# A change to a kernel

A Trainium2 kernel in raw Bass. Each change is traced through the code before it is run; then its result is given, and at the end why.

## The inputs

From the reference program:

~~~python
kernel_name = 'mk_conv_preact_d2_conv_nhwc192_r2_d35baf'
~~~

The reference program's inputs, by name, type and shape:

~~~text
x: float32 [2, 128, 128, 96]
L0_conv_w_qkv: float32 [1, 1, 96, 288]
L0_conv_b_qkv: float32 [288]
L0_conv_w_dw: float32 [3, 3, 1, 288]
L0_conv_b_dw: float32 [288]
L0_conv_temperature: float32 [1, 4, 1, 1]
L0_conv_w_out: float32 [1, 1, 96, 96]
L0_conv_b_out: float32 [96]
~~~

## The kernel

This version passes the check below. Parts that the changes do not touch are left out, as marked.

~~~python
from contextlib import ExitStack
import concourse.bass as bass
from concourse import mybir
ALU = mybir.AluOpType
ACT = mybir.ActivationFunctionType
X = mybir.AxisListType.X
F32 = mybir.dt.float32
F16 = mybir.dt.float16
BF16 = mybir.dt.bfloat16
I32 = mybir.dt.int32
U32 = mybir.dt.uint32
P = 128
B, H, W, C = 2, 128, 128, 96
# ... lines 14 to 16 left out
GN = 32
GC = C // GN
TAPS = [(dy, dx) for dy in range(3) for dx in range(3)]
WSCALE = 1024.0
# ... lines 21 to 23 left out
KK = 9
MR = MC * KK
HM, WM = W - 2, C - 2
# ... lines 27 to 34 left out
CW = 5 * CK
# ... lines 36 to 40 left out
SLAB = 16
# ... lines 42 to 55 left out
        last = nc.vector.bn_stats(stats[:, g, bass.ds(q, 1), :].rearrange("p a s -> p (a s)"),
                                  img[:, bass.ds(row, QROWS), GC * g:GC * g + GC])
    return last
def group_stats_local(nc, c, stats, part, dev):
    parts = stats[:, :, 0:NQ, :].rearrange("p g q (e s) -> p g (q e) s", s=3)
    m, v = parts[:, :, :, 1], parts[:, :, :, 2]
    c.then_wait(nc.vector.tensor_reduce(part[:, 0, :], m, X, ALU.add))
    nc.vector.tensor_reduce(part[:, 1, :], v, X, ALU.add)
    c.then_wait(nc.vector.tensor_scalar(part[:, 0, :], part[:, 0, :], 0.5 / NQ, None, ALU.mult))
    c.then_wait(nc.vector.tensor_tensor(dev[:], m, part[:, 0, :].unsqueeze(2).to_broadcast([P, GN, 2 * NQ]),
                                        ALU.subtract))
    c.then_wait(nc.vector.tensor_tensor(dev[:], dev[:], dev[:], ALU.mult))
    c.then_wait(nc.vector.tensor_reduce(part[:, 2, :], dev[:], X, ALU.add))
    c.then_wait(nc.vector.scalar_tensor_tensor(part[:, 1, :], part[:, 2, :], float(QROWS * GC // 2),
                                               part[:, 1, :], ALU.mult, ALU.add))
    c.then_wait(nc.vector.tensor_scalar(part[:, 1, :], part[:, 1, :], 1.0 / (H * GC), None, ALU.mult))
def group_stats(nc, dve, c, stats, dev, part, ps, mom, ready, summed, rooted):
    group_stats_local(nc, c, stats, part, dev)
    c.then_wait(nc.vector.tensor_copy(part[:, 3, :], part[:, 0, :]))
# ... lines 75 to 77 left out
    c.then_wait(nc.vector.tensor_tensor(part[:, 0, :], part[:, 0, :], mom[:, 0, :], ALU.subtract))
    c.then_wait(nc.vector.tensor_tensor(part[:, 0, :], part[:, 0, :], part[:, 0, :], ALU.mult))
    c.then_wait(nc.vector.tensor_tensor(part[:, 1, :], part[:, 1, :], part[:, 0, :], ALU.add))
# ... lines 81 to 83 left out
def group_stats_sums(nc, pe, k, part, ps, ready, summed):
    for step, line in ((0, 3), (1, 1)):
        pe.wait_ge(ready, step + 1)
        nc.tensor.matmul(ps[:, step, :], k["mean_ones"][:, :], part[:, line, :], start=True,
# ... lines 88 to 91 left out
def channel_moments(nc, dve, c, k, part, mom, mom_c, ps, ps_col, sems):
    group_stats(nc, dve, c, k["stats"], k["dev"], part, ps, mom, sems["stat_ready"], sems["stat_summed"],
                sems["stat_rooted"])
    c.then_wait(nc.vector.tensor_copy(mom_c[0:1].rearrange("p m (g j) -> p m g j", j=GC),
                                      mom[0:1].unsqueeze(3).to_broadcast([1, 2, GN, GC])))
    dve.sem_inc(sems["mom_row"], 1)
    dve.wait_ge(sems["mom_col"], 1)
    nc.vector.tensor_scalar(k["mom_t"][:, 0:1], ps_col[0:C, 0:1], -1.0, None, ALU.mult)
    c.then_wait(nc.vector.tensor_copy(k["mom_t"][:, 1:2], ps_col[0:C, 1:2]))
    dve.sem_inc(sems["mom_col"], 1)
def channel_moments_sums(nc, pe, k, part, mom_c, ps, ps_col, sems):
    group_stats_sums(nc, pe, k, part, ps, sems["stat_ready"], sems["stat_summed"])
    pe.wait_ge(sems["mom_row"], 1)
    for j in range(2):
        last = nc.tensor.matmul(ps_col[0:C, j:j + 1], mom_c[0:1, j, :], k["ident"][0:1, 0:1], start=True, stop=True)
    last.then_inc(sems["mom_col"], 1)
# ... lines 108 to 111 left out
def stack_rest(eng, hi, lo, wc, sem):
    by_dx = lambda t, lines, dx: t[lines].rearrange("p (a b) o -> p a b o", b=3)[:, :, dx, :]
    for dx in range(3):
        for dst, src in ((wc[32 * dx:32 * dx + 32], by_dx(hi, slice(64, C), dx)),
                         (wc[C + dx:C + dx + 1], by_dx(hi, slice(C, CV), dx)),
                         (wc[C + 3 + dx:C + 4 + dx], by_dx(lo, slice(C, CV), dx))):
            eng.dma_start(dst, src).then_inc(sem, 16)
def prepare(nc, k, ins, x, img, att_sems):
    BLOCK = 4 * C
    with ExitStack() as ctx:
        sb = lambda n, s, d: ctx.enter_context(nc.sbuf_tensor(n, s, d))
# ... lines 123 to 126 left out
        dw = sb("dw", [KK + 1, 3 * C], F32)
        dw_qk = sb("dw_qk", [KK + 1, 2 * C], F32)
# ... lines 129 to 133 left out
        half_dw = sb("half_dw", [C, 3, KK + 1], F32)
# ... lines 135 to 142 left out
        part = sb("p_part", [P, 4, GN], F32)
        mom = sb("p_mom", [P, 2, GN], F32)
        mom_c = sb("p_mom_c", [1, 2, C], F32)
# ... lines 146 to 149 left out
        zeroed, made, rounded, turned, dve_own, split, stacked, stacked_c, lined, moved, diag_a, folded = (
# ... lines 151 to 155 left out
        dw_t = ps_t[0:C, 3 * CV:3 * CV + 3 * (KK + 1)].rearrange("p (b t) -> p b t", b=3)
# ... lines 157 to 180 left out
        def _(pool):
            nc.gpsimd.memset(k["ident"][:, :], 0.0).then_inc(zeroed, 1)
            pool.wait_ge(zeroed, 1)
            nc.gpsimd.affine_select(k["ident"][:, :], k["ident"][:, :], [[-1, P]], ALU.not_equal, 1.0,
# ... lines 185 to 194 left out
            tap = lambda u: half_dw[:, :, u:KK:3]
# ... lines 196 to 202 left out
            nc.gpsimd.tensor_tensor(diag_w[:, 1], k["ident"][0:C, 0:C].unsqueeze(1).to_broadcast([C, 12, C]),
# ... lines 204 to 207 left out
            for i, op in ((1, ALU.add), (2, ALU.subtract)):
                at = 3 * i + 1
                nc.gpsimd.tensor_tensor(v_bias[:, at:at + 1], v_bias[:, at:at + 1], half_dw[:, 2, KK:KK + 1], op
# ... lines 211 to 221 left out
            for j in range(6):
                h, g = divmod(j, 3)
                at = (slice(None), slice(4 * g, 4 * g + 4), slice(C * h, C * h + C))
                pool.wait_ge(rounded, j + 1)
# ... lines 226 to 229 left out
            nc.gpsimd.memset(k["zeros"][:, :], 0.0)
# ... lines 231 to 239 left out
            nc.gpsimd.affine_select(k["same_block"][:, :], k["same_block"][:, :], [[-MC, KK], [0, MC]],
# ... lines 241 to 248 left out
            nc.gpsimd.affine_select(k["same_block"][:, :], k["same_block"][:, :], [[MC, KK], [0, MC]],
                                    ALU.is_ge, 0.0, base=MC - 1, channel_multiplier=-1)
        @block.vector
        def _(dve):
# ... lines 253 to 257 left out
            channel_moments(nc, dve, c, k, part, mom, mom_c, sums, ps_col, att_sems)
        @block.scalar
        def _(act):
            act.dma_start(w_aug[0:C, :], ins["w_qkv"].rearrange("a b c o -> (a b c) o")).then_inc(weights_in, 16)
            act.dma_start(w_aug[C:CV, :], ins["b_qkv"].rearrange("(a o) -> a o", a=1)).then_inc(weights_in, 16)
            act.dma_start(dw[0:KK, :], ins["w_dw"].rearrange("a b c o -> (a b c) o")).then_inc(weights_in, 16)
            act.dma_start(dw[KK:KK + 1, :], ins["b_dw"].rearrange("(a o) -> a o", a=1)).then_inc(weights_in, 16)
# ... lines 265 to 268 left out
            for i in range(2):
                nc.scalar.activation(of_half(b_mid[:, i, :]), by_half(b_row[:, 0:2 * C]), ACT.Copy,
                                     scale=(0.5 - i) * WSCALE)
            act.wait_ge(turned, 1)
            nc.scalar.activation(half_dw[:], dw_t, ACT.Copy, scale=0.5 * WSCALE)
            nc.scalar.activation(k["w_v"][:, :], ps_t[0:C, 2 * CV:3 * CV], ACT.Copy)
            for i, u in ((0, 0), (3, 2)):
                nc.scalar.activation(taps[:, :, 3 * i:3 * i + 3], dw_t[:, 0:2, u:KK:3], ACT.Copy, scale=WSCALE)
                nc.scalar.activation(k["taps_v"][:, 3 * i:3 * i + 3], dw_t[:, 2, u:KK:3], ACT.Copy, scale=WSCALE)
# ... lines 278 to 280 left out
            for t in range(12):
                last = nc.scalar.activation(diag_w[:, 0, t, :], k["ident"][0:C, 0:C], ACT.Identity,
                                            scale=taps[:, 0, t:t + 1])
                if t % 4 == 3:
                    last.then_inc(diag_a, 1)
            for j in range(6):
# ... lines 287 to 291 left out
                nc.scalar.activation(w_32[at], product, ACT.Copy).then_inc(rounded, 1)
            act.wait_ge(split, 6)
            stack_rest(act, wqk_hi, wqk_lo, k["wc"], stacked_c)
            group_stats_root(nc, act, k, sums, mom, att_sems["stat_summed"], att_sems["stat_rooted"])
        @block.tensor
        def _(pe):
            pe.wait_ge(zeroed, IDENT)
            pe.wait_ge(made, 1)
            rows = lambda n: k["ident"][0:n, 0:n]
# ... lines 301 to 303 left out
            for h in range(3):
                of = dw[:, 2 * C:3 * C] if h == 2 else dw_qk[:, C * h:C * h + C]
                last = nc.tensor.transpose(dw_t[:, h, :], of, rows(KK + 1))
            last.then_inc(turned, 1)
            pe.wait_ge(made, 2)
            for j in range(6):
# ... lines 310 to 314 left out
                last = nc.tensor.matmul(ps_w[j][0:CV, 0:BLOCK], w_t[:, h, :],
                                        diag_w[:, h, 4 * g:4 * g + 4, :].rearrange("p t o -> p (t o)"), start=True,
                                        stop=(g != 1), skip_group_check=True)
                if g == 1:
                    for i in range(2):
                        last = nc.tensor.matmul(ps_w[j][0:CV, 3 * C * i:3 * C * i + C], last_c[:, :],
                                                b_mid[:, i, C * h:C * h + C], start=False, stop=True,
                                                skip_group_check=True)
                last.then_inc(folded, 1)
            channel_moments_sums(nc, pe, k, part, mom_c, sums, ps_col, att_sems)
ATT_SEMS = ("stat_ready", "stat_summed", "stat_rooted", "a_dve", "padded", "ones_in", "turned", "normed", "v0_made",
            "v_made", "hi_done", "lo_done", "mom_row", "mom_col", "conv_done", "s_made", "t_made", "d_made", "y_made",
# ... lines 327 to 330 left out
def attention(nc, b, k, x, img, v_dram, x1_rows, x1_out, sems):
# ... lines 332 to 342 left out
    with ExitStack() as ctx:
        sb = lambda n, s, d: ctx.enter_context(nc.sbuf_tensor(f"{n}{b}", s, d))
# ... lines 345 to 351 left out
        part = sb("part", [P, GN], F32)
# ... lines 353 to 374 left out
        (stat_ready, stat_summed, stat_rooted, dve_own, padded, ones_in, turned, normed, v0_made, v_made, hi_done,
         lo_done, mom_row, mom_col, conv_done, s_made, t_made, d_made, y_made, qk_hi, qk_lo, gram_done, gram_out, att,
# ... lines 377 to 391 left out
        taps_of = lambda bank: bank[:, 0:3 * C].rearrange("p (t o) -> p t o", o=C)
        tail_of = lambda bank: bank[:, 3 * C:4 * C]
# ... lines 394 to 397 left out
        def _(sp):
# ... lines 399 to 405 left out
            def spread(u):
# ... lines 407 to 411 left out
                for dx in range(3):
                    sp.dma_start(flat(xc, u)[32 * dx:32 * dx + 32, 0:SLOT - dx], lo(2, dx)).then_inc(done, 16)
# ... lines 414 to 453 left out
        def _(pool):
# ... lines 455 to 460 left out
            def v_terms(u, which):
# ... lines 462 to 470 left out
                for i, (p_, q_, op) in enumerate(V_TERMS):
# ... lines 472 to 497 left out
        def _(dve):
            c = Count(dve, dve_own)
            dve.wait_ge(padded, 1)
            def first_terms():
                dve.wait_ge(normed, 2)
                out = vt[:, 0].rearrange("p (j i) x -> p i j x", i=4)
                for i, (p_, q_, op) in enumerate(V_TERMS):
# ... lines 505 to 531 left out
            def constants(u):
                plane_i, plane_f = k["plane_i"], k["plane_f"]
                if u == 2:
                    nc.vector.tensor_scalar(k["minus_ident"][:, :], k["ident"][:, :], -1.0, None, ALU.mult)
                elif u == 3:
                    nc.vector.tensor_copy(k["ident16"][:, :], k["ident"][:, :])
                elif u == 4:
                    nc.vector.tensor_copy(k["iota"][:, :], k["iota_i"][:, :])
                    nc.vector.tensor_copy(k["group_base"][:, :], plane_i[:, :])
                    nc.vector.tensor_reduce(k["own"][:, :], k["ident"][0:MR, 0:MR].rearrange("p (j d) -> p d j", d=MC),
# ... lines 542 to 547 left out
                elif u == 6:
                    nc.vector.tensor_scalar(k["group_base"][:, :], k["group_base"][:, :], plane_f[:, :], float(PLANE),
                                            ALU.subtract, ALU.mult)
                    for half_ in range(2):
                        last = nc.vector.tensor_scalar(k["own_block"][:, half_, :], k["iota"][:, 0:KK], -float(half_),
                                                       plane_f[:, :], ALU.add, ALU.is_equal)
                    c.then_wait(last)
                elif u == 7:
                    for s in range(KK):
# ... lines 557 to 559 left out
                elif u == 8:
                    nc.vector.tensor_scalar(k["first_part"][:, :], k["second_block"][:, :], -1.0, 1.0 / MC, ALU.mult,
                                            ALU.add)
                    nc.vector.tensor_scalar(k["iota_less"][:, :], k["iota"][:, 0:KK], -float(MC), None, ALU.add)
# ... lines 564 to 589 left out
            c.then_wait(nc.vector.tensor_tensor(diag[:], g_sum[:], k["ident"][0:C, 0:C].unsqueeze(1)
# ... lines 591 to 616 left out
            for r, i in enumerate(LINES):
# ... lines 618 to 661 left out
            def pivot_sum():
                c.then_wait(nc.vector.tensor_tensor(part[:, :], stat(0)[:, :, 0, 1], stat(0)[:, :, 1, 1], ALU.add))
# ... lines 664 to 667 left out
            def share(n, first, steps, j):
                i = n - first
                if 0 <= i < steps:
                    groups = range(GN * i // steps, GN * (i + 1) // steps)
# ... lines 672 to 674 left out
                    if i == steps - 1:
# ... lines 676 to 702 left out
        def _(act):
            def high(u):
# ... lines 705 to 711 left out
                nc.scalar.activation(xa[0:C, u % SLOTS, :, 1:W + 1], vt[:, u % 2], ACT.Identity, scale=mom_t[:, 1:2]
# ... lines 713 to 740 left out
            def lay_out(t):
                i, d = divmod(t, 3)
                by = k["taps_v"][:, t:t + 1]
                for to, of in ((k["wv_u"][:, t, 0:C], slice(0, C)), (k["wv_u"][:, t, C:WV], slice(0, WV - C)),
                               (k["wv_c"][:, i, 32 * d:32 * d + 32], slice(64, C))):
                    nc.scalar.activation(to, k["w_v"][:, of], ACT.Identity, scale=by)
# ... lines 747 to 781 left out
            for r, i in enumerate(LINES):
# ... lines 783 to 787 left out
            for n in range(UNITS):
# ... lines 789 to 791 left out
                nc.scalar.activation(side[:, n % 2, :, 0:C2], ps[n % 2][:, 1, 0:2 * C2].rearrange("p (j r) -> p j r", j=2), ACT.Copy, scale=1.0 / WSCALE
                                     ).then_inc(o_s, 1)
        @block.tensor
        def _(pe):
# ... lines 796 to 799 left out
            def turn(u):
# ... lines 801 to 805 left out
                for r in range(3 if u == UNITS - 1 else 4):
                    last = nc.tensor.transpose(ps_w[0:C, u % 2, r * W:r * W + W], img[:, 4 * u + 1 + r, :],
                                               k["ident"][:, :])
                last.then_inc(turned, 1)
            def conv(out, u, slot, j, lines, wa, wb, wc, ready=None):
                for i in lines:
# ... lines 812 to 815 left out
                    for dx in range(3):
                        mm(xa[:, slot, 4 * j + i, dx:dx + W], wa[:, 3 * i + dx, :], dx == 0, False)
                        mm(xb[:, slot, 4 * j + i, dx:dx + W], wb[:, 3 * i + dx, :], False, False)
# ... lines 819 to 824 left out
            def add_zeros(bank, n):
                for _ in range(n):
                    nc.tensor.matmul(bank[:, 0:2 * C2], k["zeros"][:, 0:P], k["zeros"][:, 0:2 * C2], start=True, stop=True)
            def conv_qk(n):
                bank = ps[n % 2]
                out = lambda i: bank[:, PLACE[i][0], C2 * PLACE[i][1]:C2 * PLACE[i][1] + C2]
# ... lines 831 to 834 left out
            def grams(n):
                pe.wait_ge(qk_lo, n + 1)
                for r in range(2):
                    for h in range(2):
                        v = qk[:, n % 4, r, :].rearrange("p (a o) -> p a o", a=2)[:, :, C * h:C * h + C]
                        last = nc.tensor.matmul(ps_g[0:C, C2 * h:C2 * h + C2], qk[:, n % 4, r, C * h:C * h + C], v,
                                                start=False, stop=False, skip_group_check=True)
                last.then_inc(gram_done, 1)
            rows_in(0)
            nc.tensor.transpose(ps_w[0:C, 1, 0:W], img[:, 0, :], k["ident"][:, :]).then_inc(turned, 1)
            turn(0)
            nc.tensor.matmul(ps_g[0:C, 0:2 * C2], k["zeros"][:, 0:C], k["zeros"][:, 0:2 * C2], start=True,
                             stop=False, skip_group_check=True)
# ... lines 848 to 850 left out
            for _ in range(12):
                nc.tensor.matmul(ps_g[0:C, 0:2 * C2], k["zeros"][:, 0:C], k["zeros"][:, 0:2 * C2], start=False,
                                 stop=False, skip_group_check=True)
# ... lines 854 to 865 left out
            nc.tensor.matmul(ps_g[0:C, 0:2 * C2], k["zeros"][:, 0:C], k["zeros"][:, 0:2 * C2], start=False,
                             stop=True, skip_group_check=True).then_inc(gram_done, 1)
# ... lines 868 to 870 left out
            for h in range(2):
                last = nc.tensor.transpose(ps[0][0:C, 0, C * h:C * h + C], gram[:, h, C:C2], k["ident"][0:C, 0:C])
# ... lines 873 to 875 left out
            for h in range(2):
                last = nc.tensor.transpose(ps[1][0:C, 0, C * h:C * h + C], g_sum[:, h, :], k["ident"][0:C, 0:C])
# ... lines 878 to 885 left out
            for i in LINES:
                for dx in range(3):
                    for bank, first in ((wide[i], 0), (rest[i], 32)):
                        nc.tensor.matmul(bank[:, C * dx:C * dx + C], k["wv_u"][:, 3 * i + dx, first:first + P], mix[:, :],
# ... lines 890 to 907 left out
            for n in range(1, UNITS):
# ... lines 909 to 917 left out
                if n == 17:
                    pe.wait_ge(pivot_in, 1)
                    nc.tensor.matmul(ps_s[:, 0, :], k["mean_ones"][:, :], part[:, :], start=True, stop=True
# ... lines 921 to 924 left out
def motif_grams(nc, b, k, img, x_after, f_dram, x1_rows, x1_out, att_sems, sems):
# ... lines 926 to 938 left out
    with ExitStack() as ctx:
        sb = lambda n, s, d: ctx.enter_context(nc.sbuf_tensor(f"{n}{b}", s, d))
# ... lines 941 to 950 left out
        part = sb("m_part", [P, 4, GN], F32)
# ... lines 952 to 960 left out
        sel = g_half[0:MG, 2, 0:6 * KK].rearrange("p (v j) -> p v j", j=KK)
        block_picks = sb("block_picks", [MG, 3, KK], F32)
        both = sb("both", [P, 2, 3, KK], F32)
        bank = [ctx.enter_context(nc.psum_tensor(f"ps_m{j}_{b}", [P, 512], F32)) for j in range(8)]
        acc, ps_hi, ps_lo = bank[0:4], bank[4:6], bank[6:8]
        ps_s, ps_t, ps_a = bank[7], bank[4:7], bank[0:2]
# ... lines 967 to 986 left out
        def _(sp):
            if b + 1 < B:
                for s_ in att_sems.values():
# ... lines 990 to 1023 left out
        def _(act):
            act.wait_ge(ready, 2)
            nc.scalar.activation(mom[:, 1, :], part[:, 1, :], ACT.Sqrt, bias=k["eps"][:, 0:1]).then_inc(rooted, 1)
# ... lines 1027 to 1035 left out
            def out(u):
                act.wait_ge(turn_hi, u + 1)
                for q, col in places(u):
                    if q >= 2:
                        act.wait_ge(chunk_done, q - 1)
                    last = nc.scalar.activation(columns(turned_hi[q % 2], col), six(ps_hi[u % 2]), ACT.Copy)
                last.then_inc(out_hi, 1)
# ... lines 1043 to 1049 left out
            for j in (0, 2):
                act.wait_ge(chunk_done, C // CHUNK + j // 2)
                nc.scalar.activation(g_half[:, 4 * j:4 * j + 4, :], acc[j][0:CW, 0:4 * CW]
# ... lines 1053 to 1061 left out
        def _(pe):
# ... lines 1063 to 1067 left out
            for j in range(4):
                nc.tensor.matmul(acc[j][:, 0:4 * CW], k["zeros"][:, 0:P], k["zeros"][:, 0:4 * CW], start=True,
                                 stop=False, skip_group_check=True)
            for _ in range(10):
                nc.tensor.matmul(acc[3][:, 0:4 * CW], k["zeros"][:, 0:P], k["zeros"][:, 0:4 * CW], start=False,
                                 stop=False, skip_group_check=True)
# ... lines 1074 to 1094 left out
            def gram(m, groups=range(MG)):
# ... lines 1096 to 1100 left out
                for g in groups:
                    a = (g * COLS + at) * CK
                    for t in (turned_hi[s], turned_lo[s]):
                        last = nc.tensor.matmul(acc[g // 4][:, CW * (g % 4):CW * (g % 4) + CW],
                                                turned_hi[s][0:HM, a:a + P], t[0:HM, a:a + CW], start=False, stop=False,
                                                skip_group_check=True)
# ... lines 1107 to 1109 left out
            def last_column():
                pe.wait_ge(out_hi, UNITS)
                pe.wait_ge(out_lo, UNITS)
                for j in range(3):
                    nc.tensor.matmul(ps_t[j][0:MR, 0:PER * MR], k["zeros"][:, 0:MR], k["zeros"][:, 0:PER * MR],
                                     start=True, stop=False, skip_group_check=True)
                for g in range(MG):
                    a = (g * COLS + WM - 1 - (C - CHUNK)) * CK
                    out = ps_t[g // PER][0:MR, (g % PER) * MR:(g % PER) * MR + MR]
                    for t in (turned_hi[1], turned_lo[1]):
                        nc.tensor.matmul(out.rearrange("r (p i j) -> r p i j", i=3, j=3), t[0:HM, a:a + MR],
                                         turned_hi[1][0:HM, a:a + MR].rearrange("x (j i p) -> x p i j", i=3, j=3),
                                         start=False, stop=False, skip_group_check=True)
# ... lines 1123 to 1132 left out
            for g in range(MG):
                if g in (0, 8):
                    pe.wait_ge(gram_out if g == 0 else gram_out2, 2)
                for j in range(3):
                    last = nc.tensor.matmul(ps_t[g // PER][0:MR, (g % PER) * MR:(g % PER) * MR + MR],
                                            g_half[:, g, CK * j:CK * j + MR], k["order3"][:, j, :],
                                            start=False, stop=(j == 2), skip_group_check=True)
# ... lines 1140 to 1150 left out
            nc.tensor.matmul(ps_a[0][0:MR, 0:MG * MC], k["ident"][0:MR, 0:MR],
# ... lines 1152 to 1156 left out
            nc.tensor.transpose(ps_a[1][0:MG, 0:MR], mn[:, :], k["ident"][0:MR, 0:MR]).then_inc(post_pe, 1)
            pe.wait_ge(picks, 1)
            nc.tensor.matmul(ps_s[:, 0:3 * KK], k["group_planes"][:, :],
# ... lines 1160 to 1162 left out
        def _(dve):
# ... lines 1164 to 1167 left out
            c.then_wait(nc.vector.tensor_scalar(part[:, 0, :], sums()[:, 0, :], 24.0 * per, None, ALU.mult))
            c.then_wait(nc.vector.tensor_tensor(part[:, 2, :], part[:, 0, :], part[:, 0, :], ALU.mult))
            c.then_wait(nc.vector.scalar_tensor_tensor(part[:, 1, :], sums()[:, 1, :], per, part[:, 2, :], ALU.mult,
                                                       ALU.subtract))
            dve.sem_inc(ready, 1)
            nc.vector.tensor_tensor(mom[:, 0, :], part[:, 0, :], k["pivot"][:, :], ALU.add)
# ... lines 1174 to 1194 left out
            def out(u):
                dve.wait_ge(turn_lo, u + 1)
                for q, col in places(u):
                    if q >= 2:
                        dve.wait_ge(chunk_done, q - 1)
                    last = nc.vector.tensor_scalar(columns(turned_lo[q % 2], col), six(ps_lo[u % 2]), 2.0, None,
                                                   ALU.mult)
                last.then_inc(out_lo, 1)
# ... lines 1203 to 1231 left out
                                                   img[:, SUM_ROWS * t + lo:SUM_ROWS * t + hi, :],
                                                   gain[:, g, :].unsqueeze(1).to_broadcast([P, hi - lo, C]), ALU.mult)
                c.then_wait(last)
                v = x_sum[:, q % 2, at:at + SUM_ROWS, :]
                nc.vector.tensor_tensor(v, v, mean_c[:, :].unsqueeze(1).to_broadcast([P, SUM_ROWS, C]), ALU.add
                                        ).then_inc(sum_done, 1)
            if b == 0:
                dve.wait_ge(x1_out, 16 * NQ)
            norm_half(0)
            norm_half(1)
            low_first(0)
            low_first(1)
            norm(1)
            if b > 0:
                own_gains()
            for u in range(UNITS):
                if u % NORM_EVERY == 0 and u // NORM_EVERY + 2 < PIECES:
                    norm(u // NORM_EVERY + 2)
                out(u)
                next_share(u)
                if b > 0 and u >= SUM_FIRST and (u - SUM_FIRST) % 2 == 0:
                    sum_rows((u - SUM_FIRST) // 2)
            for j in (1, 3):
                dve.wait_ge(chunk_done, C // CHUNK + j // 2)
                nc.vector.tensor_copy(g_half[:, 4 * j:4 * j + 4, :], acc[j][0:CW, 0:4 * CW]
                                      .rearrange("p (g r) -> p g r", r=CW)).then_inc(gram_out2 if j == 3 else gram_out, 1)
            for j in range(3):
                n = min(PER, MG - PER * j)
                third = slice(PER * j, PER * j + n)
                dve.wait_ge(post_pe, 3 + j + 1)
                c.then_wait(nc.vector.tensor_tensor(
                    g_all[:, third, :], ps_t[j][0:MR, 0:n * MR].rearrange("p (g r) -> p g r", r=MR),
                    k["same_block"][:, :].unsqueeze(1).to_broadcast([MR, n, MR]), ALU.mult))
                last = nc.vector.tensor_reduce(blk[:, third, :], g_all[:, third, :]
                                               .rearrange("p g (j d) -> p g d j", d=MC), X, ALU.add)
            c.then_wait(last)
            own8 = k["own"][:, :].unsqueeze(1).to_broadcast([MR, MG, MC])
            iota8 = k["iota_less"][0:MR, 0:MC].unsqueeze(1).to_broadcast([MR, MG, MC])
            c.then_wait(nc.vector.tensor_tensor(tmp[:], blk[:], own8, ALU.mult))
            dve.sem_inc(pick_pe, 1)
            dve.wait_ge(post_pe, 7)
            c.then_wait(nc.vector.scalar_tensor_tensor(
                d2[:], blk[:], -2.0, ps_a[0][0:MR, 0:MG * MC].rearrange("p (g d) -> p g d", d=MC), ALU.mult, ALU.add))
            c.then_wait(nc.vector.tensor_reduce(mn[:, :], d2[:], X, ALU.min))
            c.then_wait(nc.vector.tensor_tensor(d2[:], d2[:], mn[:, :].unsqueeze(2).to_broadcast([MR, MG, MC]),
                                                ALU.is_equal))
            c.then_wait(nc.vector.tensor_tensor(tmp[:], iota8, d2[:], ALU.mult))
            c.then_wait(nc.vector.tensor_reduce(mn[:, :], tmp[:], X, ALU.min))
            dve.sem_inc(pick_pe, 1)
            dve.wait_ge(post_pe, 8)
            c.then_wait(nc.vector.tensor_copy(nnt, ps_a[1][0:MG, 0:MR]))
            u, ge, ku, kui, t1, t2 = (sel[:, j, :] for j in range(6))
            cu, in_plane, cm = (block_picks[:, j, :] for j in range(3))
            jj = k["iota"][0:MG, 0:KK]
            jj_less = k["iota_less"][0:MG, 0:KK]
            c.then_wait(nc.vector.tensor_reduce(u, nnt.rearrange("p (j d) -> p j d", d=MC), X, ALU.max))
            c.then_wait(nc.vector.tensor_tensor(eq2.rearrange("p (j d) -> p j d", d=MC),
                                                nnt.rearrange("p (j d) -> p j d", d=MC),
                                                u.unsqueeze(2).to_broadcast([MG, KK, MC]), ALU.is_equal))
            c.then_wait(nc.vector.tensor_reduce(cm, eq2.rearrange("p (j d) -> p j d", d=MC), X, ALU.add))
            c.then_wait(nc.vector.tensor_tensor(t1, u, jj_less, ALU.subtract))
            c.then_wait(nc.vector.tensor_scalar(ge, t1, 0.0, None, ALU.is_ge))
            c.then_wait(nc.vector.tensor_scalar(t1, t1, float(KK), None, ALU.add))
            c.then_wait(nc.vector.scalar_tensor_tensor(ku, ge, -float(KK), t1, ALU.mult, ALU.add))
            c.then_wait(nc.vector.scalar_tensor_tensor(cu, ge, -1.0, jj, ALU.add, ALU.add))
            c.then_wait(nc.vector.tensor_scalar(t1, ku, 3.0, None, ALU.is_ge))
            c.then_wait(nc.vector.tensor_scalar(t2, ku, 6.0, None, ALU.is_ge))
            c.then_wait(nc.vector.tensor_tensor(kui, t1, t2, ALU.add))
            c.then_wait(nc.vector.scalar_tensor_tensor(in_plane, kui, float(C - 3), ku, ALU.mult, ALU.add))
            dve.sem_inc(picks, 1)
            dve.wait_ge(picks_spread, 1)
            c.then_wait(nc.vector.tensor_tensor(
                both[:], ps_s[:, 0:3 * KK].rearrange("p (v j) -> p v j", j=KK)
                .unsqueeze(1).to_broadcast([P, 2, 3, KK]),
                k["own_block"][:].unsqueeze(2).to_broadcast([P, 2, 3, KK]), ALU.mult))
            c.then_wait(nc.vector.tensor_reduce(k["pick"][:], both[:], X, ALU.add))
def motif_terms(nc, b, k, x, f_dram, out, gram_sems, att_sems):
    R = SLAB
    N = SLABS
    SLOTS = 4
# ... lines 1312 to 1318 stand in the diff
        near = sb("near", [P, SLOTS, NR * C], F32)
        near2 = sb("near2", [P, SLOTS, NR * C], F32)
        fc = sb("fc", [P, SLOTS, R * C], F32)
        done_rows = sb("done_rows", [P, SLOTS, R * C], F32)
# ... lines 1323 to 1329 stand in the diff
            mom = sb("t_mom", [P, 2, GN], F32)
            mom_c = sb("t_mom_c", [1, 2, C], F32)
        scale = sb("scale", [P, KK], F32)
        index = sb("index", [P, 2, 2, N], I32)
        acc = [ctx.enter_context(nc.psum_tensor(f"acc{s}_{b}", [P, R // BR, 512], F32)) for s in range(2)]
        next_sums = acc[1][:, 0, 0:2 * GN].rearrange("p (a g) -> p a g", g=GN)
        next_col = acc[1][:, 1, 0:2]
        (own, scaled, indexed, edged, prod_v, prod_p, rm_done, rnd_done, over_done, acc_done, out_ready, last_rows) = (
            sem(n) for n in ("t_dve", "scaled", "indexed", "edged", "prod_v", "prod_p", "rm_done",
                             "rnd_done", "over_done", "acc_done", "out_ready", "last_rows"))
        stored, near_in, near2_in, fc_in = ([sem(f"{n}{j}_") for j in range(SLOTS)]
                                            for n in ("stored", "near_in", "near2_in", "fc_in"))
        moved = [sem(f"moved{s}_") for s in range(2)]
        steps = [(2 * m + s, sh) for m in range(N // 2) for sh in range(KK) for s in range(2)]
        number = {st: n for n, st in enumerate(steps)}
        on_pool = [False for i, sh in steps]
        LAST = (N - 2, N - 1)
        after = {i: number[(i, KK - 1)] + 1 for i in range(N)}
        landings = lambda i: 16 * sum(1 if j < 2 else 2 for j in range(i % SLOTS, i + 1, SLOTS))
        last_row = lambda i: min(R * i + R - 1, HM - 1)
        def product_made(eng, n):
            eng.wait_ge(prod_p if on_pool[n] else prod_v, sum(p == on_pool[n] for p in on_pool[:n + 1]))
        def product_inputs(eng, n):
            i, sh = steps[n]
            s = i % SLOTS
            if sh == 0:
                eng.wait_ge(near_in[s], landings(i))
                eng.wait_ge(fc_in[s], 16 * (i // SLOTS + 1))
                eng.wait_ge(edged, 2 if i == N - 1 else 1)
            else:
                eng.wait_ge(moved[i % 2], 16 * (8 * (i // 2) + sh))
            if n >= PRODS:
                eng.wait_ge(over_done, n - PRODS + 1)
        def product(vec, n):
            i, sh = steps[n]
            s, (dy, dx) = i % SLOTS, TAPS[sh]
            fv = fc[:, s, :].rearrange("p (r c) -> p r c", c=C)[:, :, dx:dx + WM]
            nv = near[:, s, :].rearrange("p (r c) -> p r c", c=C)[:, 2 - dy:2 - dy + R, 0:WM]
            return vec.tensor_tensor(prod[:, n % PRODS], fv, nv, ALU.mult)
        def run(i):
            a = (first_row(i) - (R * i - 2)) * C
            return slice(a, a + (last_row(i) - first_row(i)) * C + WM)
        def part_run(i, h):
            a, mid = run(i).start, run(i).start + HALF * C
            return slice(a, mid) if h == 0 else slice(mid, run(i).stop)
        out_p = out[b].rearrange("y x c -> y (x c)")
        block = ctx.enter_context(nc.Block())
        @block.sync
        def _(sp):
            def load_rows(dst, src, i, sem_):
                sp.dma_start(dst[:, i % SLOTS, :], src[:, R * i * C:(R * i + R) * C]).then_inc(sem_[i % SLOTS], 16)
            if b + 1 < B:
                for s_ in gram_sems.values():
                    sp.sem_clear(s_)
            for i in range(2):
                load_rows(fc, f_dram, i, fc_in)
            for n, (i, sh) in enumerate(steps):
                if sh >= 1:
                    if sh == 1:
                        sp.wait_ge(near2_in[i % SLOTS], landings(i))
                    product_made(sp, n - 2)
                    sp.dma_start(near[MC - sh:P:MC, i % SLOTS, run(i)], near2[MC - sh:P:MC, i % SLOTS, run(i)]
                                 ).then_inc(moved[i % 2], 16)
                if sh == 5 and i + 2 < N:
                    if i >= 2:
                        product_made(sp, number[(i - 2, KK - 1)])
                        product_made(sp, number[(i - 2, KK - 2)])
                    load_rows(fc, f_dram, i + 2, fc_in)
                if sh == 7 and i in LAST:
                    sp.wait_ge(stored[i % SLOTS], 16 * (i // SLOTS))
                    sp.dma_start(done_rows[:, i % SLOTS, :], out_p[:, R * i * C:(R * i + R) * C]).then_inc(last_rows, 16)
            for i in LAST:
                for h in range(2):
                    sp.wait_ge(out_ready, LAST[0] + 2 * (i - LAST[0]) + h + 1)
                    rows = slice((R * i + R // 2 * h) * C, (R * i + R // 2 * h + R // 2) * C)
                    sp.dma_start(out_p[:, rows], done_rows[:, i % SLOTS, R // 2 * C * h:R // 2 * C * (h + 1)]
                                 ).then_inc(last_rows, 16)
            sp.wait_ge(last_rows, 16 * 3 * len(LAST))
            for j in range(SLOTS):
                sp.wait_ge(stored[j], 16 * (N // SLOTS - sum(i % SLOTS == j for i in LAST)))
        @block.gpsimd
        def _(pool):
            def gather(i, second, cells, h=0):
                s = i % SLOTS
                pool.indirect_dma_start(
                    (near2 if second else near)[:, s, cells], None, f_dram.rearrange("y (e o) -> (y e) o", o=1),
                    bass.IndirectOffsetOnAxis(ap=index[:, second, h, i:i + 1], axis=0)
                ).then_inc((near2_in if second else near_in)[s], 16)
            def add_out(i):
                pool.wait_ge(out_ready, i + 1)
                pool.dma_start(out_p[:, R * i * C:(R * i + R) * C], done_rows[:, i % SLOTS, :], accum_op=ALU.add
                               ).then_inc(stored[i % SLOTS], 16)
            nc.gpsimd.memset(near[:, 0, 0:2 * C], 0.0).then_inc(edged, 1)
            pool.wait_ge(indexed, 1)
            for second in range(2):
                gather(0, second, run(0))
                gather(1, second, run(1))
            pool.wait_ge(indexed, 2)
            for n, (i, sh) in enumerate(steps):
                if sh in (1, 3, 5, 7) and i + 2 < N:
                    product_made(pool, n)
                    if sh == 1 and i + 2 == N - 1:
                        nc.gpsimd.memset(near[:, (i + 2) % SLOTS, R * C:NR * C], 0.0).then_inc(edged, 1)
                    h = sh // 2 % 2
                    gather(i + 2, sh // 4, part_run(i + 2, h), h)
                if i >= 2 and sh == 2:
                    add_out(i - 2)
                if on_pool[n]:
                    product_inputs(pool, n)
                    product(nc.gpsimd, n).then_inc(prod_p, 1)
        @block.vector
        def _(dve):
            c = Count(dve, own)
            pick = k["pick"]
            c.then_wait(nc.vector.scalar_tensor_tensor(offset[:, :], pick[:, :, 0], float(PLANE), pick[:, :, 1],
                                                       ALU.mult, ALU.add))
            for h in range(2):
                nc.vector.scalar_tensor_tensor(index[:, :, h, :], offset[:, :].unsqueeze(2).to_broadcast([P, 2, N]),
                                               float(HALF * C * h),
                                               k["row_base"][:, :].unsqueeze(1).to_broadcast([P, 2, N]), ALU.add,
                                               ALU.add).then_inc(indexed, 1)
            c.then_wait(nc.vector.tensor_scalar(scale[:, :], k["second_block"][:, :], pick[:, 1, 2:3], None,
                                                ALU.mult))
            nc.vector.scalar_tensor_tensor(scale[:, :], k["first_part"][:, :], pick[:, 0, 2:3], scale[:, :],
                                           ALU.mult, ALU.add).then_inc(scaled, 1)
            dve.wait_ge(scaled, 1)
            if b + 1 < B:
                channel_moments(nc, dve, c, k, part, mom, mom_c, next_sums, next_col, att_sems)
# ... lines 1458 to 1466 stand in the diff
                if n < len(steps) and not on_pool[n]:
                    product_inputs(dve, n)
                    product(nc.vector, n).then_inc(prod_v, 1)
                if n >= LAG:
                    overshoot(n - LAG)
            dve.wait_ge(last_rows, 16 * len(LAST))
            for i in LAST:
                dve.wait_ge(acc_done, after[i])
                v = done_rows[:, i % SLOTS, :].rearrange("p (m c) -> p m c", c=BR * C)
                for h in range(2):
                    half = slice(R // BR // 2 * h, R // BR // 2 * (h + 1))
                    nc.vector.tensor_tensor(v[:, half], v[:, half], acc[i % 2][:, half, 0:BR * C], ALU.add
                                            ).then_inc(out_ready, 1)
        @block.scalar
        def _(act):
            def finish(i):
                act.wait_ge(acc_done, after[i])
                if i >= SLOTS:
                    act.wait_ge(stored[i % SLOTS], 16 * (i // SLOTS))
                nc.scalar.activation(done_rows[:, i % SLOTS, :].rearrange("p (m c) -> p m c", c=BR * C),
                                     acc[i % 2][:, :, 0:BR * C], ACT.Copy).then_inc(out_ready, 1)
            act.wait_ge(scaled, 1)
            if b + 1 < B:
                group_stats_root(nc, act, k, next_sums, mom, att_sems["stat_summed"], att_sems["stat_rooted"])
            for n, (i, sh) in enumerate(steps):
                product_made(act, n)
                if n >= 2:
                    act.wait_ge(rnd_done, n - 1)
                nc.scalar.activation(rnd_m[:, n % 2], prod[:, n % PRODS], ACT.Identity,
                                     bias=k["plus_round"][:, 0:1], scale=scale[:, sh:sh + 1]).then_inc(rm_done, 1)
                act.wait_ge(rm_done, n + 1)
                if n >= RNDS:
                    act.wait_ge(acc_done, n - RNDS + 1)
                nc.scalar.activation(rnd[:, n % RNDS], rnd_m[:, n % 2], ACT.Identity,
                                     bias=k["minus_round"][:, 0:1]).then_inc(rnd_done, 1)
                if i >= 2 and sh == 0:
# ... lines 1503 to 1531 stand in the diff
              for b in range(B)]
    x1_rows = [out[b].rearrange("y x c -> y (x c)") for b in range(B)]
    ins = dict(w_qkv=w_qkv, b_qkv=b_qkv, w_dw=w_dw, b_dw=b_dw, temperature=temperature, w_out=w_out, b_out=b_out)
    with ExitStack() as ctx:
        sb = lambda n, s, d: ctx.enter_context(nc.sbuf_tensor(n, s, d))
        k = dict(
            ident=sb("ident", [P, P], F32), minus_ident=sb("minus_ident", [P, P], BF16),
            zeros=sb("zeros_k", [P, 4 * CW], BF16), mean_ones=sb("mean_ones", [P, P], F32),
            eps=sb("eps", [P, 1], F32), plus_round=sb("plus_round", [P, 1], F32),
            minus_round=sb("minus_round", [P, 1], F32), group_planes=sb("group_planes", [MG, P], F32),
            own_block=sb("own_block", [P, 2, KK], F32), pick=sb("pick", [P, 2, 3], F32),
            same_head=sb("same_head", [C, C], F32), same_block=sb("same_block", [MR, MR], F32),
            order3=sb("order3", [CW, 3, MR], F32), ident16=sb("ident16", [P, P], F16), own=sb("own8", [MR, MC], F32), iota=sb("iota", [P, 32], F32),
            group_base=sb("group_base", [P, 1], F32), plane_f=sb("plane_f", [P, 1], F32),
            iota_less=sb("iota_less", [P, KK], F32), own_big=sb("own_big", [MR, MG, MC], F32),
            row_base=sb("row_base", [P, SLABS], F32), second_block=sb("second_block", [P, KK], F32), first_part=sb("first_part", [P, KK], F32),
            temp=sb("temp", [HH, 2], F32), w_out=sb("w_out_s", [HH, 2, C], F32), b_out=sb("b_out_s", [1, C], F32),
            wa=sb("wa", [P, 12, 2 * C], F16), wb=sb("wb", [P, 12, 2 * C], F16), wc=sb("wc", [XCR, 4, 2 * C], F16),
            ones_v=sb("ones_v", [6, SLOT], F16), edge=sb("edge", [XCR, W], F16),
            stats=sb("stats", [P, GN, NQ + 1, 6], F32), dev=sb("dev", [P, GN, 2 * NQ], F32),
            wv_u=sb("wv_u", [C, 12, WV], F32), wv_c=sb("wv_c", [C, 4, XCR], F32),
            last_row=sb("last_row", [1, 2, XCR], F32), minus_low=sb("minus_low", [P, 1], F32),
            mom_t=sb("mom_t", [C, 2], F32), plane_i=sb("plane_i", [P, 1], I32), iota_i=sb("iota_i", [P, 32], I32),
            w_v=sb("w_v", [C, CV], F32), taps_v=sb("taps_v", [C, 12], F32),
            pivot=sb("pivot", [P, GN], F32), sums=sb("sums", [P, 2, 2, GN], F32),
        )
        x1_out = ctx.enter_context(nc.semaphore("x1_out"))
        gram_sems = {n: ctx.enter_context(nc.semaphore(n)) for n in GRAM_SEMS}
        att_sems = {n: ctx.enter_context(nc.semaphore(n)) for n in ATT_SEMS}
        for b in range(B):
            with nc.sbuf_tensor(f"img{b}", [P, H, C], F32) as img:
                if b == 0:
                    prepare(nc, k, ins, x, img, att_sems)
                attention(nc, b, k, x, img, v_dram[b], x1_rows[b], x1_out, att_sems)
                motif_grams(nc, b, k, img, x[b + 1] if b + 1 < B else None, f_dram[b], x1_rows[b], x1_out, att_sems,
                            gram_sems)
            motif_terms(nc, b, k, x, f_dram[b], out, gram_sems, att_sems)
_INS = ["x", "L0_conv_w_qkv", "L0_conv_b_qkv", "L0_conv_w_dw", "L0_conv_b_dw", "L0_conv_temperature",
        "L0_conv_w_out", "L0_conv_b_out"]
def kernel(**inputs):
    import numpy as np
    import concourse.bacc as bacc
    from concourse import mybir as my
    from concourse.bass_utils import run_bass_kernel_spmd
    nc = bacc.Bacc("TRN2", target_bir_lowering=False, num_devices=1)
    arrays, args = {}, []
    for name in _INS:
        a = np.ascontiguousarray(inputs[name])
        arrays[f"in_{name}"] = a
        args.append(nc.dram_tensor(f"in_{name}", a.shape, my.dt.from_np(a.dtype), kind="ExternalInput").ap())
    out = nc.dram_tensor("out_0", (B, H, W, C), F32, kind="ExternalOutput").ap()
    build(nc, *args, out)
    r = run_bass_kernel_spmd(nc, [arrays], core_ids=[0])
    return r.results[0]["out_0"]
~~~

## The check

Each version is built for the chip and then run in the instruction-level simulator with its race detector on. The run must end, and the outputs must be finite and agree with the reference within bounds. A version can fail by a data race, a semaphore race, a deadlock, NaN or inf, wrong values, a read of memory that it has not written, or a refusal by the build. The simulator fills memory that was never written with NaN and refuses most reads of bytes that still belong to an earlier tile.

## Change 1, to the kernel above

~~~diff
--- before.py
+++ after.py
@@ -1312,7 +1312,7 @@
     NR = R + 2
     BR = 4
     HALF = NR // 2
-    PRODS, RNDS = 4, 3
+    PRODS, RNDS, OVERS = 4, 4, 3
     with ExitStack() as ctx:
         sb = lambda n, s, d: ctx.enter_context(nc.sbuf_tensor(f"{n}{b}", s, d))
         sem = lambda n: ctx.enter_context(nc.semaphore(f"{n}{b}"))
@@ -1323,7 +1323,7 @@
         prod = sb("prod", [P, PRODS, R, WM], F32)
         rnd_m = sb("rnd_m", [P, 2, R, WM], F32)
         rnd = sb("rnd", [P, RNDS, R, WM], F32)
-        over = sb("over", [P, 2, R, WM], BF16)
+        over = sb("over", [P, OVERS, R, WM], BF16)
         offset = sb("offset", [P, 2], F32)
         if b + 1 < B:
             part = sb("t_part", [P, 4, GN], F32)
@@ -1458,9 +1458,9 @@
             def overshoot(n):
                 sh = steps[n][1]
                 dve.wait_ge(rnd_done, n + 1)
-                if n >= 2:
-                    dve.wait_ge(acc_done, n - 1)
-                nc.vector.scalar_tensor_tensor(over[:, n % 2], prod[:, n % PRODS], scale[:, sh:sh + 1],
+                if n >= OVERS:
+                    dve.wait_ge(acc_done, n - OVERS + 1)
+                nc.vector.scalar_tensor_tensor(over[:, n % OVERS], prod[:, n % PRODS], scale[:, sh:sh + 1],
                                                rnd[:, n % RNDS], ALU.mult, ALU.is_lt).then_inc(over_done, 1)
             LAG = 2
             for n in range(len(steps) + LAG):
@@ -1503,29 +1503,36 @@
                     finish(i - 2)
         @block.tensor
         def _(pe):
-            for n, (i, sh) in enumerate(steps):
+            def out(n, m):
+                i, sh = steps[n]
                 dx = TAPS[sh][1]
-                bank = acc[i % 2]
+                return acc[i % 2][:, m, 0:BR * C].rearrange("p (r c) -> p r c", c=C)[:, :, dx:dx + WM]
+            def rounded(n):
+                i, sh = steps[n]
                 if sh == 0:
-                    if i == 0 and b + 1 < B:
-                        channel_moments_sums(nc, pe, k, part, mom_c, next_sums, next_col, att_sems)
-                    if i == 1 and b + 1 < B:
-                        pe.wait_ge(att_sems["mom_col"], 2)
                     if i >= 2:
                         pe.wait_ge(out_ready, i - 1)
                     for m in range(R // BR):
-                        nc.tensor.matmul(bank[:, m, 0:BR * C], k["zeros"][:, 0:P], k["zeros"][:, 0:BR * C],
+                        nc.tensor.matmul(acc[i % 2][:, m, 0:BR * C], k["zeros"][:, 0:P], k["zeros"][:, 0:BR * C],
                                          start=True, stop=False, skip_group_check=True)
-                o = lambda m: bank[:, m, 0:BR * C].rearrange("p (r c) -> p r c", c=C)[:, :, dx:dx + WM]
                 pe.wait_ge(rnd_done, n + 1)
                 for m in range(R // BR):
-                    nc.tensor.matmul(o(m), k["ident"][:, :], rnd[:, n % RNDS, BR * m:BR * m + BR, :], start=False,
+                    nc.tensor.matmul(out(n, m), k["ident"][:, :], rnd[:, n % RNDS, BR * m:BR * m + BR, :], start=False,
                                      stop=False, skip_group_check=True)
+            def excess(n):
                 pe.wait_ge(over_done, n + 1)
                 for m in range(R // BR):
-                    last = nc.tensor.matmul(o(m), k["minus_ident"][:, :], over[:, n % 2, BR * m:BR * m + BR, :],
-                                            start=False, stop=(sh == KK - 1), skip_group_check=True)
+                    last = nc.tensor.matmul(out(n, m), k["minus_ident"][:, :], over[:, n % OVERS, BR * m:BR * m + BR, :],
+                                            start=False, stop=(steps[n][1] == KK - 1), skip_group_check=True)
                 last.then_inc(acc_done, 1)
+            rounded(0)
+            for n in range(len(steps)):
+                ahead = n + 1 < len(steps) and steps[n + 1][1] > 0
+                if ahead:
+                    rounded(n + 1)
+                excess(n)
+                if n + 1 < len(steps) and not ahead:
+                    rounded(n + 1)
 def build(nc, x, w_qkv, b_qkv, w_dw, b_dw, temperature, w_out, b_out, out):
     f_dram = [nc.dram_tensor(f"f_planes{b}", (H, PLANE), F32).ap() for b in range(B)]
     v_dram = [[nc.dram_tensor(f"v_{n}{b}", (r, (H // 4 - SLOTS) * SLOT), F16).ap() for n, r in (("a", P), ("b", P), ("c", C))]
~~~

### Trace

1. The hunks in order.
- Constants: `PRODS, RNDS, OVERS = 4, 4, 3`. `rnd` goes from 3 slots to 4, and `OVERS` is new.
- `over` goes from 2 slots to `OVERS` = 3.
- `overshoot(n)`: the guard on `acc_done` and the slot index move from modulus 2 to modulus 3.
- PE body: the loop is split into `out`, `rounded` and `excess`, with `rounded(n + 1)` issued before `excess(n)` unless step n+1 has `sh == 0`. The lines calling `channel_moments_sums(...)` and `pe.wait_ge(att_sems["mom_col"], 2)` are removed. PSUM `acc[0]`, `acc[1]`, `next_sums`, `next_col` and semaphores `rnd_done`, `over_done`, `acc_done`, `out_ready`, `mom_row`, `mom_col`, `stat_*` are touched.

2. Space. `WM` = 94 and `R` = 16, so a slot of `rnd` is 16·94·4 = 6016 bytes and a slot of `over` is 3008. Growth is 9024 bytes per partition. Local tensors after the change: near 27648, near2 27648, fc 24576, done_rows 24576, prod 24064, rnd_m 12032, rnd 24064, over 9024, which is 173632. The small ones (offset 8, part 512, mom 256, mom_c 768, scale 36, index 128) bring this to 175340. `img` has left its `with` block. The constants in `k` depend on `NQ`, `SLOT`, `WV` and `XCR`, whose definitions are left out. `stats` plus `dev` is 4864 bytes for `NQ` = 4 and 8960 for `NQ` = 8, so the unseen value moves the total by about 4 KiB. Taking the others from their uses, `k` comes to about 36 to 40 KB. The total lands near 211 to 215 KB against roughly 212992 usable. The exact total cannot be formed; a refusal for space is possible but not shown.

3. `over` slots. `overshoot(3)` writes slot 0 after `dve.wait_ge(acc_done, 1)`, which the last matmul of `excess(0)` raises. A middle trip, n = 70, waits for 68, so `excess(67)` has read slot 1. The last, n = 143, waits for 141, and `excess(140)` used slot 2, as 143 % 3 = 2. Step count is 4·9·2 = 72 per image with `N` = 8, so the indices 70 and 143 need correction in the next step.

4. Corrected: `steps` has 72 entries. The middle trip is n = 35: it waits for 33, `excess(32)`, and both use slot 2. The last is n = 71: it waits for 69, `excess(68)`, and both use slot 2. `then_inc(acc_done, 1)` sits on a matmul, and the Trainium skill's TensorE page says matmuls complete in program order, so all four reads of the slot are done. This closes.

5. `rnd` slots. ACT writes `rnd[:, n % 4]` after `acc_done >= n - 3`, meaning `excess(n - 4)` is done. Was `rounded(n - 4)` issued before it? `rounded(m)` is always issued before `excess(m)`: `rounded(0)` comes first, and `rounded(n + 1)` comes in trip n. DVE's read of `rnd` at n-4 finished before `over_done` reached n-3, which `excess(n - 4)` waited for. Both readers are covered.

6. Does the look-ahead lock the pipeline? `rounded(n + 1)` needs `rnd_done >= n + 2`. ACT at step n+1 needs the product n+1, `rnd_done >= n`, and `acc_done >= n - 2`, raised by `excess(n - 3)`, already issued. Product n+1 needs `over_done >= n - 2`, from `overshoot(n - 3)`, which needs `acc_done >= n - 5`. None needs `excess(n)`. DVE makes product n+1 before `overshoot(n - 1)`, in line with `LAG = 2`. No cycle lies here.

7. Slab changes. Steps 18 and 19 have `sh == 0` with slabs 2 and 3. At n = 17 `ahead` is false: `excess(17)` comes first, then `rounded(18)`, which waits for `out_ready >= 1`. `finish(0)` on ACT needs `after[0]` = 17 and is issued by ACT in step 18, after its `rnd_done`. At n = 18 `ahead` is false again, so `excess(18)` precedes `rounded(19)`, which needs `finish(1)` with `after[1]` = 18. That closes. With `start=True` on zeros the bank's bits are cleared, and the previous slab of that bank has ended. Two groups in `acc[0]` and `acc[1]` use different banks, so interleaving them clears nothing of the other's.

8. Operands. `ident` with fp32 `rnd`, and `minus_ident` with bf16 `over`, keep their earlier dtypes. `out(n, m)` gives the same columns as the old `o(m)`. The `stop` flag uses `steps[n][1]`, the right step. Nothing new here is illegal.

9. Now the removed block. For b = 0, `b + 1 < B` holds since `B` = 2. The DVE still runs, before its product loop, `channel_moments(nc, dve, c, k, part, mom, mom_c, next_sums, next_col, att_sems)`. Inside it stands `dve.wait_ge(sems["mom_col"], 1)`. Which instruction raises `mom_col` to 1? The printed one is `last.then_inc(sems["mom_col"], 1)` in `channel_moments_sums`, a PE routine. DVE's own `dve.sem_inc(sems["mom_col"], 1)` comes after the wait.

10. Does another PE site call it here? The new PE body is complete in the diff: `out`, `rounded`, `excess`, `rounded(0)` and the loop. None calls `channel_moments_sums`. The call in `prepare` served b = 0's attention, in an earlier block. `motif_grams` for b = 0 has SP loop over `att_sems.values()` under `if b + 1 < B`; the loop body is left out. The same semaphores are reused with absolute targets beginning at 1, which requires them to be zero again by this point, so an old count cannot be what is meant to satisfy the wait.

11. The statistics also need PE earlier. `group_stats_sums` has `pe.wait_ge(ready, step + 1)` and the matmuls with `part[:, line, :]` into `ps`; the matching DVE lines are left out, but both DVE and ACT's `group_stats_root` are handed `stat_summed`, whose producer in this block was the removed routine. Thus both engines can stall even before `mom_col`.

12. Follow the stall. DVE stays in `channel_moments`, so `prod_v` stays 0. All products are on DVE, since `on_pool` is all False. ACT's `product_made(act, 0)` and therefore `rnd_done` never advance. PE issues the zero matmuls of `rounded(0)` and then sits at `pe.wait_ge(rnd_done, 1)`. SP and Pool wait on `product_made` as well. No instruction can release DVE.

13. The removed `pe.wait_ge(att_sems["mom_col"], 2)` protected `acc[1]`, where `next_sums` and `next_col` live. Without it slab 1's zero matmuls are no longer explicitly held behind DVE's moment reads. In this version `rounded(1)` is reached only after `excess(0)`, which needs DVE products, so the stall comes first.

14. Weighing. The slot counts and the look-ahead order are sound. The missing `channel_moments_sums` in the b = 0 block is certain on every schedule: DVE waits for a PE increment that no instruction makes. The space total is the one fault that could be met earlier, but the printed lines do not establish it. The forecast is a hang.

Verdict before the run: it deadlocks (chance of passing: 2 in 100).

### Result

The version deadlocked.

~~~text
DeadlockException: Deadlock detected!
simulate(): machine quiescent with 49 timeline(s) still parked — deadlock:
  core 0 I-10496: parked on SemWait { wait: SyncWait { sync_type: semaphore, id: 194, ant_name: Some("prod_v0"), wait_mode: sem_ge_imm, wait_value: Some(1), wait_reg: None }, receive_overhead_ns: 0 }
  core 0 I-10680: parked on SemWait { wait: SyncWait { sync_type: semaphore, id: 194, ant_name: Some("prod_v0"), wait_mode: sem_ge_imm, wait_value: Some(3), wait_reg: None }, receive_overhead_ns: 8 }
  core 0 I-10816: parked on SemWait { wait: SyncWait { sync_type: semaphore, id: 129, ant_name: Some("stat_summed"), wait_mode: sem_ge_imm, wait_value: Some(1), wait_reg: None }, receive_overhead_ns: 7 }
  core 0 I-11288: parked on SemWait { wait: SyncWait { sync_type: semaphore, id: 129, ant_name: Some("stat_summed"), wait_mode: sem_ge_imm, wait_value: Some(2), wait_reg: None }, receive_overhead_ns: 8 }
[cut]
~~~

## Trying a fix

Steps 9 to 12 already found the fault. The cut message matches them: `stat_summed` is awaited at 1 and 2, which only the removed `channel_moments_sums` could raise, and `prod_v0` at 1 and 3 is starved behind it. Step 13's `mom_col` guard must return too.

~~~diff
--- before.py
+++ after.py
@@ -1511,4 +1511,8 @@
                 i, sh = steps[n]
                 if sh == 0:
+                    if i == 0 and b + 1 < B:
+                        channel_moments_sums(nc, pe, k, part, mom_c, next_sums, next_col, att_sems)
+                    if i == 1 and b + 1 < B:
+                        pe.wait_ge(att_sems["mom_col"], 2)
                     if i >= 2:
                         pe.wait_ge(out_ready, i - 1)
~~~

`rounded(0)` now issues the moment matmuls before any wait on `rnd_done`, so DVE can leave `channel_moments`. `rounded(1)` waits for `mom_col` at 2 before it zeroes `acc[1]`. Both steps have `sh == 0`, so each line runs once, in the old order. Slot guards and the look-ahead hold on recount, and the patch takes no memory. The remaining risk is a fault in the new order that the early stall hid. Chance of passing: 93 in 100.

The patched version passed the check.

The run confirms that the deadlock is gone and that no check fails behind it; the patched version was not run on a chip. The patch cures the fault and gives up nothing of the look-ahead or the slot counts. That the `mom_col` guard "must return" is more than the printed lines show, and no run tested that wait alone: `rounded(1)` follows `excess(0)`, whose wait on `over_done` is met only by `overshoot(0)`, which DVE issues after `channel_moments`. Restoring the wait keeps the old body's explicit order. "which only the removed `channel_moments_sums` could raise" rests on a left-out line of `group_stats_sums`.

## Why change 1 failed

The deciding rule comes from the code: a wait needs an increment that some instruction makes. Before the change, the PE loop called `channel_moments_sums(...)` under `if i == 0 and b + 1 < B`, ahead of its first wait on `rnd_done`, so DVE and ACT had their partner. The Trainium skill's page on debugging hangs names unsatisfiable semaphore waits as a cause, so a chip would hang too (not run).

The trace in hindsight. The forecast was right. Step 9 decided it, by pairing DVE's surviving `channel_moments` with the removed PE call; step 11 came closest to the message by placing the stall before `mom_col`, at the statistics. Step 3 took n = 70 as a middle trip and n = 143 as the last; `steps` has only 72 entries per image, and step 4 corrected this.

Step 11 rested partly on left-out DVE and ACT lines, and step 10 on a left-out loop body over `att_sems.values()`. The message settles that no old count met the `stat_summed` waits. Step 2 partly guessed the space total; the simulator was reached, so the build did not refuse for space.

Step 13 rightly says that slab 1's zero matmuls were no longer explicitly held. Its own remark that `rounded(1)` comes only after `excess(0)` also gives an order behind DVE's moment reads, through `over_done`; the restored line makes that order explicit again. The ring counts of steps 4 to 6 recount correctly and fit the pass of the patched version.

To carry over. When one engine's body is rewritten into helpers, list every call and wait of the old body and find each in the new one, above all calls whose partner routines still run on other engines.
